# A change to a kernel

A Trainium2 kernel in raw Bass. Each change is traced through the code before it is run; then its result is given, and at the end why.

## The inputs

From the reference program:

~~~python
kernel_name = 'mk_conv_preact_d2_conv_nchw384_5fe62c'
_drawn_inputs = setup_inputs
def setup_inputs(seed: int = 0):
    np.random.seed(seed)
    _w = jnp.asarray
    def _rec_inputs():
        import jax
        import jax.numpy as jnp
        _gk = jax.random.key(seed)
        x = -0.0001836 + 1 * jax.random.normal(jax.random.fold_in(_gk, 1), (8, 384, 128, 128), jnp.float32)
        return x
    x = _rec_inputs()
    def _L0_conv_setup():
        import jax, jax.numpy as jnp
        import numpy as np
        from jax import lax
        C = 384
        key = jax.random.key(seed)
        k1, k2 = jax.random.split(key)
        x = jax.random.normal(k1, (16, C, 128, 128), dtype=jnp.float32)
        k = jax.random.normal(k2, (C, 1, 3, 3), dtype=jnp.float32)
        return {'x': x, 'k': k}
    _L0_conv_all = _L0_conv_setup()
    _L0_conv_in = {k: v for k, v in _L0_conv_all.items() if k in ('k', )}
    del _L0_conv_all
    def _L1_conv_setup():
        import jax, jax.numpy as jnp
        import numpy as np
        STRIDE = 1
        PAD = 3
        def _dwconv(x, w, stride, pad):
            C = x.shape[1]
            return jax.lax.conv_general_dilated(x, w, window_strides=(stride, stride), padding=[(pad, pad), (pad, pad)], dimension_numbers=('NCHW', 'OIHW', 'NCHW'), feature_group_count=C)
        key = jax.random.key(seed)
        k1, k2 = jax.random.split(key)
        x = jax.random.normal(k1, (16, 384, 64, 64), dtype=jnp.float32)
        k_sz = 7
        fan_out = 1 * k_sz * k_sz
        std = np.sqrt(2.0 / fan_out).astype(np.float32)
        weight = jax.random.normal(k2, (384, 1, k_sz, k_sz), dtype=jnp.float32) * std
        return {'x': x, 'weight': weight}
    _L1_conv_all = _L1_conv_setup()
    _L1_conv_in = {k: v for k, v in _L1_conv_all.items() if k in ('weight', )}
    del _L1_conv_all
    return {
        "x": x,
        "L0_conv_k": _L0_conv_in["k"],
        "L1_conv_weight": _L1_conv_in["weight"],
    }
def setup_inputs(seed=0):
    import zlib
    import numpy as np
    out = dict(_drawn_inputs(seed))
    spreads = {}
    factors = {}
    for name, (base, spread) in spreads.items():
        noise = np.random.default_rng([zlib.crc32(name.encode()), seed]).standard_normal(out[name].shape)
        drawn = base * np.exp(spread * noise) if base else spread * noise
        out[name] = jnp.asarray(drawn.astype(out[name].dtype))
    for name, factor in factors.items():
        out[name] = (out[name] * factor).astype(out[name].dtype)
    return out
~~~

## The kernel

This version passes the check below.

~~~python
from contextlib import ExitStack
import concourse.bass as bass
from concourse import mybir
F32, F16, BF16 = mybir.dt.float32, mybir.dt.float16, mybir.dt.bfloat16
ALU = mybir.AluOpType
ACT = mybir.ActivationFunctionType
AXX = mybir.AxisListType.X
P = 128
W = 128
GC = 12
NI = 4
CC = 4
CPU_ = GC // CC
RING = 4
BODY = RING * CPU_
AHEAD = 6
CONV2 = 4
K1, K2 = 3, 7
P1 = W + 4
O1 = 2
P2 = W + 4
O2 = 4
L1 = NI * P1
L2 = NI * P2 + 4
BL = 32
NB = P // BL
WIN = 42
HALO = 5
EDGE = 36
TERMS = 3
KW = TERMS * WIN
LANDED = 16 * TERMS * NB
CUT = 4
ZS, WS = 64.0, 256.0
EPS = 1e-5
Q = 32
QW = Q + K1 - 1
V1P = Q + QW - 1
V1 = V1P * K1 * 2
B1 = P * K1 * 2
R1 = QW * K1 * 2
V2P = WIN + BL - 1
V2 = V2P * K2
B2 = BL * K2
def conv_program(nc, x, k1_in, k2_in, out):
    G = x.shape[1] // GC
    HALVES = x.shape[0] // NI
    UNITS = G * HALVES
    NCH = UNITS * CPU_
    GCH = HALVES * CPU_
    assert HALVES == 2 and NCH % BODY == 0 and NCH >= 3 * BODY
    v1_all = nc.dram_tensor("v1_all", (G, GC * V1), F16, kind="Internal").ap()
    v2_all = nc.dram_tensor("v2_all", (G, 2 * GC * V2), F16, kind="Internal").ap()
    rows1 = nc.dram_tensor("rows1", (G * GC, Q, R1), F16, kind="Internal").ap()
    rows2 = nc.dram_tensor("rows2", (G, 2 * GC, WIN, B2), F16, kind="Internal").ap()
    with ExitStack() as ctx:
        def sb(name, shape, dt):
            return ctx.enter_context(nc.sbuf_tensor(name, shape, dt))
        def sem(name):
            return ctx.enter_context(nc.semaphore(name))
        X = sb("X", [P, RING, GC, NI, W], F32)
        H1 = sb("H1", [P, 2, 2, CC, L1], F16)
        H2 = sb("H2", [P, 2, 2, CC, L2], F16)
        BT = sb("BT", [P, 2, NB, CC, L2], F16)
        Z = sb("Z", [P, NI, CC * W], F32)
        DUMP = sb("DUMP", [P, 2, CC * W], BF16)
        BAND1 = sb("BAND1", [P, GC, B1], F16)
        BAND2 = sb("BAND2", [P, 2, GC, B2], F16)
        BN = sb("BN", [P, CPU_, NI, 6], F32)
        MQ1 = sb("MQ1", [P, NI, 2], F32)
        SS = sb("SS", [P, CPU_, NI, 2], F32)
        ST = sb("ST", [P, 2, NI, 2], F32)
        TMP = sb("TMP", [P, 2, 6, NI], F32)
        RB = sb("RB", [P, 2, 2, 2, NI], F32)
        SC = sb("SC", [P, 2, G], F32)
        ONES1 = sb("ONES1", [P, P], F32)
        ONES2 = sb("ONES2", [P, P], F32)
        PS = ctx.enter_context(nc.psum_tensor("PS", [P, 8, 512], F32))
        PA, PB = PS[:, 0:4, :], PS[:, 4:8, :]
        PST = PS[:, CC - 1, 0:CPU_ * 2 * NI]
        wk = X[0:G, RING - 1, :, :, :].rearrange("g b c d -> g (b c d)")
        v1_sb = wk[:, 0:GC * V1 // 2].bitcast(F16)
        at = [GC * V1 // 2]
        def work(n):
            at[0] += n
            assert at[0] <= GC * NI * W
            return wk[:, at[0] - n:at[0]]
        NW1, NW2 = GC * K1 * K1, GC * K2 * K2
        w1_sb, w1_t = work(NW1), work(NW1)
        w2_sb, rot_a, rot_b = work(NW2), work(NW2), work(NW2)
        w2_sum = work(NW2)
        mx = work(2)
        inv = work(2)
        diag = work(2 * G)
        onesg = work(P)
        bt2 = BT[0:G, :, :, :, :].rearrange("g a b c d -> g (a b c d)")
        v2_sb = bt2[:, 0:2 * GC * V2]
        taps_loaded = [sem("taps_loaded1"), sem("taps_loaded2")]
        zeroed = sem("zeroed")
        prep = [sem("prep1"), sem("prep2")]
        scales_summed = sem("scales_summed")
        vectors_stored = [sem("vectors_stored1"), sem("vectors_stored2")]
        blocks_zeroed = sem("blocks_zeroed")
        passed = sem("passed")
        x_loaded = [sem(f"x_loaded{r}") for r in range(BODY)]
        stored = [sem(f"stored{r}") for r in range(BODY)]
        gathered = [sem(f"gathered{q}") for q in range(2)]
        rows1_cut = [sem("rows1_cut_first"), sem("rows1_cut_rest")]
        rows2_cut = [sem("rows2_cut_first"), sem("rows2_cut_rest")]
        band1_loaded = [sem(f"band1_loaded{c}") for c in range(CPU_)]
        band2_loaded = [sem(f"band2_loaded{k}") for k in range(2)]
        bn_done = sem("bn_done")
        mq_ready = sem("mq_ready")
        fin = [sem("fin1"), sem("fin2")]
        summed = [sem("summed1"), sem("summed2")]
        root = [sem("root1"), sem("root2")]
        normed = [sem("normed1"), sem("normed2")]
        hi_done = [sem("hi_done1"), sem("hi_done2")]
        lo_done = [sem("lo_done1"), sem("lo_done2")]
        conv1_done, conv2_done = sem("conv1_done"), sem("conv2_done")
        y_done = sem("y_done")
        squared = sem("squared")
        out_done = sem("out_done")
        PREP = (3 + 3 + 2 * K1 + 1, 3 * (K2 + 1) + 3 + 3 + 2 * K2 + 1)
        FIN = 10
        def ring(n):
            return (n // CPU_) % RING
        def xs(n, img):
            c = n % CPU_
            return X[:, ring(n), c * CC:(c + 1) * CC, img, :]
        def flat32(tile):
            dims = " ".join("abcdef"[:len(tile.shape) - 1])
            return tile.rearrange(f"p {dims} -> p ({dims})").bitcast(F32)
        def part(H, n, which, img, off, pitch):
            return H[:, n % 2, which, :, off + img * pitch:off + img * pitch + W]
        def banks2(n):
            return PA if n in (NCH - CONV2, NCH - CONV2 + 2) else PB
        def walk(eng, slot):
            for t in range(-5, BODY):
                slot(t, lambda n: n)
            with eng.Fori(1, NCH // BODY - 1) as i:
                for t in range(BODY):
                    slot(t + BODY, lambda n: n - BODY + i * BODY)
            for t in range(NCH - BODY, NCH + 6):
                slot(t, lambda n: n)
        def wait_apart(eng, semaphore, value):
            eng.wait_ge(semaphore, value)
            if not isinstance(value, int):
                eng.sem_inc(passed, 1)
        def real(n):
            return 0 <= n < NCH
        block = ctx.enter_context(nc.Block())
        @block.sync
        def _(sp):
            sp.dma_start(w1_sb, k1_in.rearrange("(g c) o i j -> g (c o i j)", c=GC)).then_inc(taps_loaded[0], 16)
            sp.dma_start(w2_sb, k2_in.rearrange("(g c) o i j -> g (c o i j)", c=GC)).then_inc(taps_loaded[1], 16)
            def cut1(g0, g1):
                sp.dma_start(rows1[g0 * GC:g1 * GC],
                             bass.AP(v1_all.tensor, g0 * GC * V1 + (Q - 1) * 2 * K1,
                                     [[V1, (g1 - g0) * GC], [-2 * K1, Q], [1, R1]])).then_inc(rows1_cut[g0 > 0], 16)
            def cut2(g0, g1):
                sp.dma_start(rows2[g0:g1].rearrange("g c r k -> (g c) r k"),
                             bass.AP(v2_all.tensor, g0 * 2 * GC * V2 + (WIN - 1) * K2,
                                     [[V2, (g1 - g0) * 2 * GC], [-K2, WIN], [1, B2]])).then_inc(rows2_cut[g0 > 0], 16)
            def window(b):
                top = b * BL - HALO
                lo_row, hi_row = (0, EDGE) if b == 0 else (P - EDGE, P) if b == NB - 1 else (top, top + WIN)
                return lo_row, hi_row, lo_row - top
            def gather(n, k):
                q, which = n % 2, (0, 1, 0)[k]
                for b in (0, 2, 1, 3):
                    lo_row, hi_row, r0 = window(b)
                    first = TERMS * r0 + k
                    sp.dma_start(BT[first:first + TERMS * (hi_row - lo_row - 1) + 1:TERMS, q, b, :, :],
                                 H2[lo_row:hi_row, q, which, :, :]).then_inc(gathered[q], 16)
            def load(n, at):
                c, half = n % CPU_, (n // CPU_) % HALVES
                ch0 = (at(n - n % GCH) // GCH) * GC + c * CC
                for img in range(NI):
                    src = x[half * NI + img, bass.ds(ch0, CC), :, :].rearrange("c h w -> h c w")
                    sp.dma_start(xs(n, img), src).then_inc(x_loaded[n % BODY], 16)
            def slot(t, at):
                n = t + 2
                if real(n) and n % GCH < CPU_:
                    c = n % CPU_
                    g = at(n - c) // GCH
                    if n >= GCH:
                        if n == GCH:
                            sp.wait_ge(rows1_cut[1], 16)
                        wait_apart(sp, conv1_done, at(n) - CPU_ + 1)
                    elif n == 0:
                        sp.wait_ge(rows1_cut[0], 16)
                        sp.wait_ge(zeroed, 8)
                    for q in range(P // Q):
                        m0, m1 = max(q * Q - 1, 0), min((q + 1) * Q + 1, P)
                        k0 = (m0 - (q * Q - 1)) * 2 * K1
                        sp.dma_start(BAND1[q * Q:(q + 1) * Q, c * CC:(c + 1) * CC, m0 * 2 * K1:m1 * 2 * K1],
                                     rows1[bass.ds(g * GC + c * CC, CC), :, k0:k0 + (m1 - m0) * 2 * K1]
                                     .rearrange("c r k -> r c k")).then_inc(band1_loaded[c], 16)
                n = t
                if real(n) and n % GCH == 0:
                    g = at(n) // GCH
                    half = (n // GCH) % 2
                    if n == 0:
                        sp.wait_ge(prep[1], PREP[1])
                        sp.dma_start(v2_all, v2_sb).then_inc(vectors_stored[1], 16)
                        sp.wait_ge(vectors_stored[1], 16)
                        cut2(0, CUT)
                        sp.wait_ge(rows2_cut[0], 16)
                    elif n >= 2 * GCH:
                        if n == 2 * GCH:
                            sp.wait_ge(rows2_cut[1], (G // CUT - 1) * 16)
                        wait_apart(sp, conv2_done, at(n) - GCH)
                    for k, which in enumerate((0, 0, 1)):
                        sp.dma_start(BAND2[k:KW:TERMS, half, :, :],
                                     rows2[bass.ds(g, 1), which * GC:(which + 1) * GC, :, :]
                                     .rearrange("g c r k -> r (g c) k")).then_inc(band2_loaded[half], 16)
                if 0 < t < G // CUT:
                    cut2(t * CUT, (t + 1) * CUT)
                n = t + AHEAD
                if real(n) and n >= AHEAD - 3:
                    if n // CPU_ == RING - 1:
                        sp.wait_ge(vectors_stored[0], 16)
                        sp.wait_ge(vectors_stored[1], 16)
                        sp.wait_ge(scales_summed, 2)
                    if n >= BODY:
                        wait_apart(sp, stored[n % BODY], (at(n - n % BODY) // BODY) * (16 * NI))
                    load(n, at)
                n = t - 3
                if real(n):
                    if n < 2:
                        sp.wait_ge(blocks_zeroed, 1)
                    else:
                        wait_apart(sp, conv2_done, at(n) - 1)
                    wait_apart(sp, hi_done[1], NI * at(n) + NI)
                    gather(n, 0)
                    gather(n, 2)
                    wait_apart(sp, lo_done[1], NI * at(n) + NI)
                    gather(n, 1)
            for n in range(AHEAD - 3):
                load(n, lambda m: m)
            sp.wait_ge(prep[0], PREP[0])
            sp.dma_start(v1_all, v1_sb).then_inc(vectors_stored[0], 16)
            sp.wait_ge(vectors_stored[0], 16)
            cut1(0, 1)
            cut1(1, G)
            walk(sp, slot)
            for place in range(BODY):
                sp.wait_ge(stored[place], NCH // BODY * 16 * NI)
        @block.vector
        def _(dve):
            v = nc.vector
            done = [0, 0]
            w1v = w1_t.rearrange("g (c i j) -> g c i j", c=GC, i=K1)
            sq = lambda a: a.rearrange("g (c i j) -> g c i j", c=GC, i=K2)
            v1v = v1_sb.rearrange("g (c p j s) -> g c p j s", c=GC, p=V1P, j=K1)
            v2v = v2_sb.rearrange("g (s c p j) -> g s c p j", s=2, c=GC, p=V2P)
            def step(layer, ins):
                done[layer] += 1
                ins.then_inc(prep[layer], 1)
            def settle(layer):
                dve.wait_ge(prep[layer], done[layer])
            def add_rotations():
                prev = w2_sb
                for turn in range(3):
                    rot = (rot_a, rot_b, rot_a)[turn]
                    for i in range(K2):
                        step(1, v.tensor_copy(sq(rot)[:, :, i, :], sq(prev)[:, :, :, K2 - 1 - i]))
                    settle(1)
                    step(1, v.tensor_tensor(w2_sum, w2_sb if turn == 0 else w2_sum, rot, ALU.add))
                    settle(1)
                    prev = rot
            def prepare(layer):
                w, t, wt = ((w1_sb, w1_t, w1_t), (w2_sum, rot_b, rot_b))[layer]
                m, r = mx[:, layer:layer + 1], inv[:, layer:layer + 1]
                step(layer, v.tensor_scalar(t, w, -1.0, None, ALU.mult))
                settle(layer)
                step(layer, v.tensor_tensor(t, t, w, ALU.max))
                settle(layer)
                step(layer, v.reduce_max(m, t, AXX))
                settle(layer)
                step(layer, v.tensor_scalar(m, m, 1e-30, None, ALU.max))
                settle(layer)
                step(layer, v.reciprocal(r, m))
                settle(layer)
                step(layer, v.tensor_scalar(wt, w, r, WS, ALU.mult, ALU.mult))
                d = diag[:, layer * G:(layer + 1) * G]
                dve.wait_ge(zeroed, 4)
                step(layer, v.tensor_scalar(d, d, m, None, ALU.mult))
                settle(layer)
                if layer == 0:
                    rows = [(v1v[:, :, Q + 1 - dy, :, 0], v1v[:, :, Q + 1 - dy, :, 1], w1v[:, :, dy, :])
                            for dy in range(K1)]
                else:
                    rows = [(v2v[:, 0, :, WIN - K1 - dy, :], v2v[:, 1, :, WIN - K1 - dy, :], sq(wt)[:, :, dy, :])
                            for dy in range(K2)]
                    dve.wait_ge(zeroed, 11)
                for hi, lo, taps in rows:
                    step(layer, v.tensor_copy(hi, taps))
                settle(layer)
                for hi, lo, taps in rows:
                    step(layer, v.tensor_tensor(lo, taps, hi, ALU.subtract))
                assert done[layer] == PREP[layer]
            def take_scales(layer):
                dve.wait_ge(scales_summed, layer + 1)
                step(layer, v.tensor_scalar(SC[:, layer, :], PS[:, 7, layer * G:(layer + 1) * G],
                                            (1.0, 0.25)[layer] / (ZS * WS), None, ALU.mult))
                settle(layer)
            dve.wait_ge(taps_loaded[0], 16)
            prepare(0)
            take_scales(0)
            def finish(layer, u0, u):
                f, tmp, rb = fin[layer], TMP[:, layer], RB[:, layer, u0 % 2]
                mean, msq = ST[:, layer, :, 0], ST[:, layer, :, 1]
                steps = [0]
                def nxt(ins, wait=True):
                    steps[0] += 1
                    ins.then_inc(f, 1)
                    if wait:
                        dve.wait_ge(f, u * FIN + steps[0])
                dve.wait_ge(summed[layer], u + 1)
                if layer == 0:
                    nxt(v.tensor_copy(ST[:, 0, :, :], PST[:, 0:2 * NI].rearrange("p (i s) -> p i s", s=2)))
                else:
                    nxt(v.tensor_reduce(ST[:, 1, :, :], PST.rearrange("p (c i s) -> p i s c", c=CPU_, s=2), AXX,
                                        ALU.add))
                nxt(v.tensor_tensor(tmp[:, 0], mean, mean, ALU.mult))
                nxt(v.tensor_tensor(tmp[:, 1], msq, tmp[:, 0], ALU.subtract))
                nxt(v.tensor_scalar(tmp[:, 2], tmp[:, 1], 0.0, EPS, ALU.max, ALU.add))
                dve.wait_ge(root[layer], u + 1)
                nxt(v.reciprocal(tmp[:, 4], tmp[:, 3]))
                nxt(v.tensor_tensor(tmp[:, 0], tmp[:, 2], tmp[:, 4], ALU.mult))
                nxt(v.tensor_tensor(tmp[:, 1], tmp[:, 0], tmp[:, 4], ALU.mult))
                nxt(v.tensor_scalar(tmp[:, 5], tmp[:, 1], -0.5, 1.5, ALU.mult, ALU.add))
                nxt(v.scalar_tensor_tensor(rb[:, 0], tmp[:, 4], ZS, tmp[:, 5], ALU.mult, ALU.mult))
                nxt(v.scalar_tensor_tensor(rb[:, 1], mean, -1.0, rb[:, 0], ALU.mult, ALU.mult))
                assert steps[0] == FIN
            def add_conv2(n, at):
                if real(n):
                    c = n % CPU_
                    g = at(n - n % GCH) // GCH
                    dve.wait_ge(conv2_done, at(n) + 1)
                    y = X[:, ring(n), c * CC:(c + 1) * CC, :, :].rearrange("p c i w -> p (c i w)")
                    v.scalar_tensor_tensor(y, banks2(n).rearrange("p b w -> p (b w)"),
                                           SC[:, 1, bass.ds(g, 1)], y, ALU.mult, ALU.add).then_inc(out_done, 1)
            def slot(t, at):
                n = t - 3
                if real(n) and n % CPU_ == 0:
                    finish(1, n // CPU_, at(n) // CPU_)
                n = t + 1
                if real(n) and n % CPU_ == 0:
                    finish(0, n // CPU_, at(n) // CPU_)
                if t == 1:
                    take_scales(1)
                if t <= NCH:
                    add_conv2(t - 5, at)
                n = t - 3
                if real(n):
                    for img in range(NI):
                        m = NI * at(n) + img
                        dve.wait_ge(normed[1], m + 1)
                        dve.wait_ge(hi_done[1], m + 1)
                        v.tensor_tensor(part(H2, n, 1, img, O2, P2),
                                        Z[:, img, :].rearrange("p (c w) -> p c w", c=CC),
                                        part(H2, n, 0, img, O2, P2), ALU.subtract).then_inc(lo_done[1], 1)
                n = t + 4
                if real(n):
                    c = n % CPU_
                    dve.wait_ge(x_loaded[n % BODY], (at(n - n % BODY) // BODY + 1) * (16 * NI))
                    for img in range(NI):
                        v.bn_stats(BN[:, c, img, :], xs(n, img)).then_inc(bn_done, 1)
                    if c == CPU_ - 1:
                        wait_apart(dve, bn_done, NI * at(n) + NI)
                        u = at(n - c) // CPU_
                        for img in range(NI):
                            v.bn_aggr(MQ1[:, img, :], BN[:, :, img, :]).then_inc(mq_ready, 1)
                        dve.wait_ge(mq_ready, u * (NI + 2) + NI)
                        v.tensor_tensor(TMP[:, 0, 0], MQ1[:, :, 0], MQ1[:, :, 0], ALU.mult).then_inc(mq_ready, 1)
                        dve.wait_ge(mq_ready, u * (NI + 2) + NI + 1)
                        v.tensor_tensor(MQ1[:, :, 1], MQ1[:, :, 1], TMP[:, 0, 0], ALU.add).then_inc(mq_ready, 1)
                n = t
                if real(n):
                    c = n % CPU_
                    g = at(n - n % GCH) // GCH
                    dve.wait_ge(conv1_done, at(n) + 1)
                    for img in range(NI):
                        v.scalar_tensor_tensor(xs(n, img), PA[:, :, img * W:(img + 1) * W],
                                               SC[:, 0, bass.ds(g, 1)], xs(n, img), ALU.mult, ALU.add,
                                               accum_out=SS[:, c, img, 0:1]).then_inc(y_done, 1)
                if t > NCH:
                    add_conv2(t - 5, at)
                if t == -1:
                    dve.wait_ge(taps_loaded[1], 16)
                    add_rotations()
                if t == 0:
                    prepare(1)
            walk(dve, slot)
        @block.scalar
        def _(act):
            def normalise2(n, at):
                m = NI * at(n)
                rb = RB[:, 1, (n // CPU_) % 2]
                for img in range(NI):
                    if real(n + 3):
                        act.wait_ge(lo_done[0], m + 3 * NI + img + 1)
                    else:
                        act.wait_ge(lo_done[1], m - NI + img + 1)
                    nc.scalar.activation(Z[:, img, :].rearrange("p (c w) -> p c w", c=CC), xs(n, img),
                                         ACT.Identity, bias=rb[:, 1, img:img + 1],
                                         scale=rb[:, 0, img:img + 1]).then_inc(normed[1], 1)
            def normalise1(n, img, at):
                m = NI * at(n)
                rb = RB[:, 0, (n // CPU_) % 2]
                if img == 0:
                    if n == 0:
                        act.wait_ge(zeroed, 9)
                    if n >= 2:
                        wait_apart(act, conv1_done, at(n) - 1)
                if real(n - 4):
                    act.wait_ge(lo_done[1], m - 4 * NI + img + 1)
                elif n > 0:
                    act.wait_ge(lo_done[0], m - NI + img + 1)
                nc.scalar.activation(part(H1, n, 0, img, O1, P1), xs(n, img), ACT.Identity,
                                     bias=rb[:, 1, img:img + 1],
                                     scale=rb[:, 0, img:img + 1]).then_inc(hi_done[0], 1)
                nc.scalar.activation(Z[:, img, :].rearrange("p (c w) -> p c w", c=CC), xs(n, img),
                                     ACT.Identity, bias=rb[:, 1, img:img + 1],
                                     scale=rb[:, 0, img:img + 1]).then_inc(normed[0], 1)
            def store(n, img, at):
                c, half = n % CPU_, (n // CPU_) % HALVES
                ch0 = (at(n - n % GCH) // GCH) * GC + c * CC
                if img == 0:
                    wait_apart(act, out_done, at(n) + 1)
                dst = out[half * NI + img, bass.ds(ch0, CC), :, :].rearrange("c h w -> h c w")
                act.dma_start(dst, xs(n, img)).then_inc(stored[n % BODY], 16)
            def take_root(layer, u):
                act.wait_ge(fin[layer], u * FIN + 4)
                nc.scalar.activation(TMP[:, layer, 3], TMP[:, layer, 2], ACT.Sqrt).then_inc(root[layer], 1)
            def square(n, at):
                for img in range(NI):
                    act.wait_ge(y_done, NI * at(n) + img + 1)
                    if n > 0 or img >= 2:
                        act.wait_ge(squared, NI * at(n) + img - 1)
                    nc.scalar.activation(DUMP[:, img % 2].rearrange("p (c w) -> p c w", c=CC), xs(n, img), ACT.Square,
                                         accum_out=SS[:, n % CPU_, img, 1:2]).then_inc(squared, 1)
            def slot(t, at):
                n = t - 3
                if real(n) and n % CPU_ == 0:
                    take_root(1, at(n) // CPU_)
                n = t + 1
                if real(n) and n % CPU_ == 0:
                    take_root(0, at(n) // CPU_)
                n = t - 3
                if real(n):
                    if n % CPU_ == 0:
                        act.wait_ge(fin[1], (at(n) // CPU_) * FIN + FIN)
                    normalise2(n, at)
                n = t + 1
                if real(n) and n % CPU_ == 0:
                    act.wait_ge(fin[0], (at(n) // CPU_) * FIN + FIN)
                for img in range(NI):
                    if real(t + 1):
                        normalise1(t + 1, img, at)
                    if real(t - 5):
                        store(t - 5, img, at)
                if real(t):
                    square(t, at)
            walk(act, slot)
        @block.gpsimd
        def _(pool):
            g = nc.gpsimd
            g.memset(v1_sb.bitcast(F32), 0.0).then_inc(zeroed, 1)
            g.memset(diag, 0.0).then_inc(zeroed, 1)
            pool.wait_ge(zeroed, 2)
            for k in range(2):
                d = diag[:, k * G:(k + 1) * G]
                g.affine_select(out=d, in_=d, compare_op=ALU.not_equal, fill=1.0, base=0, pattern=[[-1, G]],
                                channel_multiplier=1).then_inc(zeroed, 1)
            g.memset(onesg, 1.0).then_inc(zeroed, 1)
            g.memset(ONES1[:], 1.0 / P).then_inc(zeroed, 1)
            g.memset(ONES2[:], 1.0 / (GC * P * W)).then_inc(zeroed, 1)
            for whole in (BAND1[:], H1[:]):
                g.memset(flat32(whole), 0.0).then_inc(zeroed, 1)
            for whole in (H2[:], v2_sb):
                g.memset(flat32(whole), 0.0).then_inc(zeroed, 1)
            pool.wait_ge(zeroed, 11)
            def high_parts2(n, at):
                u = at(n - n % CPU_) // CPU_
                wait_apart(pool, fin[1], u * FIN + FIN)
                if n >= 2:
                    wait_apart(pool, gathered[n % 2], ((at(n) - n % 2) // 2) * LANDED)
                rb = RB[:, 1, (n // CPU_) % 2]
                for img in range(NI):
                    g.tensor_scalar(part(H2, n, 0, img, O2, P2), xs(n, img), rb[:, 0, img:img + 1],
                                    rb[:, 1, img:img + 1], ALU.mult, ALU.add).then_inc(hi_done[1], 1)
            def low_parts1(n, at):
                for img in range(NI):
                    wait_apart(pool, normed[0], NI * at(n) + img + 1)
                    wait_apart(pool, hi_done[0], NI * at(n) + img + 1)
                    g.tensor_tensor(part(H1, n, 1, img, O1, P1), Z[:, img, :].rearrange("p (c w) -> p c w", c=CC),
                                    part(H1, n, 0, img, O1, P1), ALU.subtract).then_inc(lo_done[0], 1)
            def slot(t, at):
                if real(t - 3):
                    high_parts2(t - 3, at)
                if real(t + 1):
                    low_parts1(t + 1, at)
                if t == 1:
                    pool.wait_ge(vectors_stored[1], 16)
                    g.memset(flat32(BT[:]), 0.0).then_inc(blocks_zeroed, 1)
            walk(pool, slot)
        @block.tensor
        def _(pe):
            mm = nc.tensor.matmul
            def spread_scales(layer):
                pe.wait_ge(prep[layer], PREP[layer])
                at = slice(layer * G, (layer + 1) * G)
                mm(PS[:, 7, at], onesg, diag[:, at], start=True, stop=True).then_inc(scales_summed, 1)
                pe.wait_ge(prep[layer], PREP[layer] + 1)
            pe.wait_ge(zeroed, 7)
            spread_scales(0)
            def sums(t, at):
                u = t - 2
                if real(u) and u % CPU_ == 0:
                    pe.wait_ge(squared, NI * at(u) + NI * CPU_)
                    pe.wait_ge(y_done, NI * at(u) + NI * CPU_)
                    mm(PST, ONES2[:], SS[:].rearrange("p c i s -> p (c i s)"), start=True,
                       stop=True).then_inc(summed[1], 1)
                u = t + 2
                if real(u) and u % CPU_ == 0:
                    pe.wait_ge(mq_ready, (at(u) // CPU_ + 1) * (NI + 2))
                    if real(t):
                        pe.wait_ge(y_done, NI * at(t) + NI)
                    mm(PST[:, 0:2 * NI], ONES1[:], MQ1[:].rearrange("p i s -> p (i s)"), start=True,
                       stop=True).then_inc(summed[0], 1)
            def copied(t, at):
                if real(t - 3) and (t - 3) % CPU_ == 0:
                    pe.wait_ge(fin[1], (at(t - 3) // CPU_) * FIN + 1)
                if real(t + 1) and (t + 1) % CPU_ == 0:
                    pe.wait_ge(fin[0], (at(t + 1) // CPU_) * FIN + 1)
            def slot(t, at):
                n = t
                for ch in range(CC):
                    if not real(n):
                        continue
                    c = n % CPU_
                    if ch == 0:
                        pe.wait_ge(band1_loaded[c], (at(n - n % GCH) // GCH) * 64 + 64)
                        pe.wait_ge(lo_done[0], NI * at(n) + NI)
                        if n >= 1:
                            pe.wait_ge(y_done, NI * at(n))
                    if ch == CC - 1:
                        copied(t, at)
                    band = BAND1[:, c * CC + ch, :].rearrange("p (m j s) -> p j s m", m=P, j=K1)
                    k = 0
                    for j in range(K1):
                        for which, ws in ((0, 0), (1, 0), (0, 1)):
                            data = H1[:, n % 2, which, ch, :].rearrange("p (i q) -> p i q", i=NI)
                            last = mm(PA[:, ch, :], band[:, j, ws, :], data[:, :, O1 - 1 + j:O1 - 1 + j + W],
                                      start=k == 0, stop=k == 3 * K1 - 1)
                            k += 1
                    if ch == CC - 1:
                        last.then_inc(conv1_done, 1)
                if t == 1:
                    spread_scales(1)
                n = t - 4
                if real(n):
                    c = n % CPU_
                    half = (n // GCH) % 2
                    pe.wait_ge(band2_loaded[half], (at(n - n % BODY) // BODY + 1) * (16 * TERMS))
                    pe.wait_ge(gathered[n % 2], ((at(n) - n % 2) // 2 + 1) * LANDED)
                    if n == NCH - CONV2:
                        pe.wait_ge(y_done, NI * NCH)
                    elif n > NCH - CONV2:
                        pe.wait_ge(out_done, n - 1)
                    elif n >= 1:
                        pe.wait_ge(out_done, at(n))
                    for ch in range(CC):
                        if ch == CC - 1 and n == NCH - CONV2:
                            copied(t, at)
                        band = BAND2[0:KW, half, c * CC + ch, :].rearrange("p (m j) -> p j m", m=BL)
                        for j in range(K2):
                            for b in range(NB):
                                rows = BT[0:KW, n % 2, b, ch, O2 - K2 // 2 + j:]
                                rows = bass.AP(rows.tensor, rows.offset, [rows.ap[0], [P2, NI], [1, W]])
                                last = mm(banks2(n)[b * BL:(b + 1) * BL, ch, :], band[:, j, :],
                                          rows, start=j == 0, stop=j == K2 - 1, tile_position=(0, b * BL))
                    last.then_inc(conv2_done, 1)
                sums(t, at)
            walk(pe, slot)
def kernel(**inputs):
    import numpy as _np
    import concourse.bacc as _bacc
    from concourse import mybir as _mybir
    from concourse.bass_utils import run_bass_kernel_spmd as _run
    nc = _bacc.Bacc("TRN2", target_bir_lowering=False, num_devices=1)
    arrays, args = {}, []
    for name in ("x", "L0_conv_k", "L1_conv_weight"):
        a = _np.ascontiguousarray(inputs[name])
        arrays[f"in_{name}"] = a
        args.append(nc.dram_tensor(f"in_{name}", a.shape, _mybir.dt.from_np(a.dtype), kind="ExternalInput").ap())
    shape = tuple(inputs["x"].shape)
    args.append(nc.dram_tensor("out_y", shape, _mybir.dt.float32, kind="ExternalOutput").ap())
    conv_program(nc, *args)
    r = _run(nc, [arrays], core_ids=[0])
    return r.results[0]["out_y"]
~~~

## The check

Each version is built for the chip and then run in the instruction-level simulator with its race detector on. The run must end, and the outputs must be finite and agree with the reference within bounds. A version can fail by a data race, a semaphore race, a deadlock, NaN or inf, wrong values, a read of memory that it has not written, or a refusal by the build. The simulator fills memory that was never written with NaN and refuses most reads of bytes that still belong to an earlier tile. The race detector takes semaphore waits and drains, with what follows from them, as order. Queue order serves between TensorE's matmuls and transposes, except in the row-tile case below; on another engine it does not order a compute instruction's write after an earlier compute instruction's read, whatever the distance. It also counts as data races, when nothing orders them, two engines on one PSUM bank and 32-partition quadrant, reads included; two matmuls from different row tiles of one tiling mode into one bank and quadrant; and two Pool instructions in which different Q7 cores both read or both write the same 16 partitions, the cores being counted from each operand's start partition. A wait on an engine's compute instruction covers its earlier compute instructions. Most reads of SBUF or PSUM bytes last written under another tensor's name are refused, padding included.

## Change 1, to the kernel above

~~~diff
--- before.py
+++ after.py
@@ -26,10 +26,10 @@
 NB = P // BL
 WIN = 42
 HALO = 5
-EDGE = 36
 TERMS = 3
 KW = TERMS * WIN
-LANDED = 16 * TERMS * NB
+LANDED = 16 * TERMS
+ROWS = P + 2 * HALO
 CUT = 4
 ZS, WS = 64.0, 256.0
 EPS = 1e-5
@@ -53,6 +53,7 @@
     v2_all = nc.dram_tensor("v2_all", (G, 2 * GC * V2), F16, kind="Internal").ap()
     rows1 = nc.dram_tensor("rows1", (G * GC, Q, R1), F16, kind="Internal").ap()
     rows2 = nc.dram_tensor("rows2", (G, 2 * GC, WIN, B2), F16, kind="Internal").ap()
+    staged = nc.dram_tensor("staged", (2, 2, ROWS, CC * L2), F16, kind="Internal").ap()
     with ExitStack() as ctx:
         def sb(name, shape, dt):
             return ctx.enter_context(nc.sbuf_tensor(name, shape, dt))
@@ -100,10 +101,12 @@
         prep = [sem("prep1"), sem("prep2")]
         scales_summed = sem("scales_summed")
         vectors_stored = [sem("vectors_stored1"), sem("vectors_stored2")]
-        blocks_zeroed = sem("blocks_zeroed")
         passed = sem("passed")
         x_loaded = [sem(f"x_loaded{r}") for r in range(BODY)]
         stored = [sem(f"stored{r}") for r in range(BODY)]
+        high_staged = [sem(f"high_staged{q}") for q in range(2)]
+        low_staged = [sem(f"low_staged{q}") for q in range(2)]
+        halo_zeroed = sem("halo_zeroed")
         gathered = [sem(f"gathered{q}") for q in range(2)]
         rows1_cut = [sem("rows1_cut_first"), sem("rows1_cut_rest")]
         rows2_cut = [sem("rows2_cut_first"), sem("rows2_cut_rest")]
@@ -162,17 +165,16 @@
                 sp.dma_start(rows2[g0:g1].rearrange("g c r k -> (g c) r k"),
                              bass.AP(v2_all.tensor, g0 * 2 * GC * V2 + (WIN - 1) * K2,
                                      [[V2, (g1 - g0) * 2 * GC], [-K2, WIN], [1, B2]])).then_inc(rows2_cut[g0 > 0], 16)
-            def window(b):
-                top = b * BL - HALO
-                lo_row, hi_row = (0, EDGE) if b == 0 else (P - EDGE, P) if b == NB - 1 else (top, top + WIN)
-                return lo_row, hi_row, lo_row - top
+            def stage(n, which, done):
+                q = n % 2
+                sp.dma_start(staged[q, which, HALO:HALO + P, :],
+                             H2[:, q, which, :, :].rearrange("p c l -> p (c l)")).then_inc(done[q], 16)
             def gather(n, k):
                 q, which = n % 2, (0, 1, 0)[k]
-                for b in (0, 2, 1, 3):
-                    lo_row, hi_row, r0 = window(b)
-                    first = TERMS * r0 + k
-                    sp.dma_start(BT[first:first + TERMS * (hi_row - lo_row - 1) + 1:TERMS, q, b, :, :],
-                                 H2[lo_row:hi_row, q, which, :, :]).then_inc(gathered[q], 16)
+                rows = staged[q, which, 0:WIN, :]
+                rows = bass.AP(rows.tensor, rows.offset, [[CC * L2, WIN], [BL * CC * L2, NB], [1, CC * L2]])
+                sp.dma_start(BT[k:KW:TERMS, q, :, :, :].rearrange("p b c l -> p b (c l)"),
+                             rows).then_inc(gathered[q], 16)
             def load(n, at):
                 c, half = n % CPU_, (n // CPU_) % HALVES
                 ch0 = (at(n - n % GCH) // GCH) * GC + c * CC
@@ -228,14 +230,21 @@
                     load(n, at)
                 n = t - 3
                 if real(n):
-                    if n < 2:
-                        sp.wait_ge(blocks_zeroed, 1)
+                    q, turn = n % 2, (at(n) - n % 2) // 2
+                    if n >= 2:
+                        wait_apart(sp, gathered[q], turn * LANDED)
                     else:
+                        sp.wait_ge(halo_zeroed, 64)
+                    wait_apart(sp, hi_done[1], NI * at(n) + NI)
+                    stage(n, 0, high_staged)
+                    wait_apart(sp, lo_done[1], NI * at(n) + NI)
+                    stage(n, 1, low_staged)
+                    if n >= 2:
                         wait_apart(sp, conv2_done, at(n) - 1)
-                    wait_apart(sp, hi_done[1], NI * at(n) + NI)
+                    wait_apart(sp, high_staged[q], turn * 16 + 16)
                     gather(n, 0)
                     gather(n, 2)
-                    wait_apart(sp, lo_done[1], NI * at(n) + NI)
+                    wait_apart(sp, low_staged[q], turn * 16 + 16)
                     gather(n, 1)
             for n in range(AHEAD - 3):
                 load(n, lambda m: m)
@@ -244,6 +253,12 @@
             sp.wait_ge(vectors_stored[0], 16)
             cut1(0, 1)
             cut1(1, G)
+            sp.wait_ge(zeroed, 9)
+            for rows in (slice(0, HALO), slice(HALO + P, ROWS)):
+                for q in range(2):
+                    sp.dma_start(staged[q, :, rows, :].rearrange("s r l -> r s l"),
+                                 H1[0:HALO].rearrange("p a s c l -> p (a s c l)")[:, 0:2 * CC * L2]
+                                 .rearrange("p (s l) -> p s l", s=2)).then_inc(halo_zeroed, 16)
             walk(sp, slot)
             for place in range(BODY):
                 sp.wait_ge(stored[place], NCH // BODY * 16 * NI)
@@ -488,7 +503,8 @@
                 u = at(n - n % CPU_) // CPU_
                 wait_apart(pool, fin[1], u * FIN + FIN)
                 if n >= 2:
-                    wait_apart(pool, gathered[n % 2], ((at(n) - n % 2) // 2) * LANDED)
+                    wait_apart(pool, high_staged[n % 2], ((at(n) - n % 2) // 2) * 16)
+                    wait_apart(pool, low_staged[n % 2], ((at(n) - n % 2) // 2) * 16)
                 rb = RB[:, 1, (n // CPU_) % 2]
                 for img in range(NI):
                     g.tensor_scalar(part(H2, n, 0, img, O2, P2), xs(n, img), rb[:, 0, img:img + 1],
@@ -504,9 +520,6 @@
                     high_parts2(t - 3, at)
                 if real(t + 1):
                     low_parts1(t + 1, at)
-                if t == 1:
-                    pool.wait_ge(vectors_stored[1], 16)
-                    g.memset(flat32(BT[:]), 0.0).then_inc(blocks_zeroed, 1)
             walk(pool, slot)
         @block.tensor
         def _(pe):
~~~

### Trace

1. The diff, hunk by hunk.
   - Constants: `EDGE` goes, `LANDED` drops from 192 to 48, `ROWS` = 138 is new.
   - A DRAM tensor `staged` (2, 2, 138, CC*L2 = 2128) F16 is added.
   - Semaphores: `blocks_zeroed` goes; `high_staged[2]`, `low_staged[2]` and `halo_zeroed` come.
   - `window` and the four-block `gather` become `stage` (H2 to `staged`) and a one-DMA `gather` (`staged` to BT).
   - SP's slot for n = t-3 gets new waits.
   - The SP preamble gets four halo DMAs that read H1.
   - Pool's `high_parts2` waits on the staged semaphores, and Pool's memset of BT goes.

2. Indices of `gather`. Block b formerly began at row 32b-5; `staged` holds H2 row p at p+5, so the block starts at staged row 32b. The source AP is `[[CC * L2, WIN], [BL * CC * L2, NB], [1, CC * L2]]`, that is [42, 4, 2128]. The highest row is 96+41 = 137 of 138. The destination `BT[k:KW:TERMS, q, :, :, :]` is 42 partitions (k, k+3, ... k+123), then 4 blocks, then 2128 elements. The partition step stays in dim 0 and shapes agree. Three k values fill partitions 0..125, exactly the KW rows that conv2 reads.

3. Is BT still written everywhere without the memset? Each gather writes all 42 rows of each of the 4 blocks, with the full 2128 elements, so edge rows come from the halo rows of `staged`. Padding columns come from H2, zeroed by Pool (`zeroed` 10) before Pool's first `hi_done`. BT also holds `v2_sb` on partitions 0..G-1. SP waits `vectors_stored[1]` at t=0, before the first gather at t=3. That covers the DMA's read of those bytes, and `prep[1]` covers the DVE writes. The memset's disappearance does no harm.

4. The counts. `gather` now issues one DMA per k, three per n: 48 = `LANDED`. PE waits `(turn+1)*LANDED`: for n=0, 48; n=2, 96; n=190, 96*48. SP waits `gathered[q], turn * LANDED` before `stage(n)` overwrites `staged[q]`: for n=2, 48, the whole of gather(0). `high_staged` and `low_staged` each get 16 per turn, waited at turn*16+16. No two DMAs on one staged semaphore are in flight together, since SP waits for each before the next turn. For `gathered`, turn t+1 starts only after 48 per turn has landed, so partial counts cannot mix.

5. H2 reuse. `high_parts2(n)` waits `high_staged` and `low_staged` at turn*16; for n=2 that is 16 each, so both reads of H2[q=0] have landed. DVE writes H2 low parts after `hi_done[1]` of the same image, which follows Pool's wait. So H2 overwrites are ordered behind the stage reads.

6. BT reuse. For n>=2 SP keeps `wait_apart(sp, conv2_done, at(n) - 1)`, placed after both stage issues and before gather. For n=2 this is 1, conv2 of n=0, the last reader of BT[q=0]. Closed. A deadlock? conv2(n-2) needs gather(n-2), issued earlier on SP, and `out_done`, which does not need SP's slot for n. The `lo_done` wait ahead of the high gather delays but needs only Pool, ACT and DVE work; nothing there waits for gather(n).

7. The halo DMAs: `sp.wait_ge(zeroed, 9)`, then four DMAs from `H1[0:HALO]`. Counting Pool's increments: v1_sb 1, diag 2, two selects 4, onesg 5, ONES1 6, ONES2 7, BAND1 8, H1 9. So the source is written and zero at that point. The source is `[:, 0:2 * CC * L2]` = 4256 elements of H1's 2*2*4*528 = 8448, in bounds. The destination is [5, 2, 2128], matching. Four times 16 = 64, as `sp.wait_ge(halo_zeroed, 64)` at t=3 says. The writes to `staged` therefore precede the first gather.

8. The source's other side: who next writes H1[0:5], elements 0..4255? One H1 parity is 2*4*528 = 4224 elements, so the read covers all of parity 0 and the first 32 elements of parity 1. ACT's `normalise1(0, img)` at t=-1 writes `part(H1, 0, 0, img, O1, P1)` on all 128 partitions: from element 2 on, inside the read region. Is that write held until the halo reads have landed?

9. Its waits in ACT: `act.wait_ge(zeroed, 9)` for n=0, which is the very value that releases the halo DMAs rather than their end; `real(n - 4)` and `n > 0` are both false; before it `fin[0]` at 4 and then at 10. Following `fin[0]`: DVE `finish(0, 0)` waits `summed[0]` 1; PE's sums at t=-2 wait `mq_ready` 6; DVE's bn_stats for n=0,1,2 wait `x_loaded[0..2]`. Those loads are issued by `for n in range(AHEAD - 3)`, ahead of the halo DMAs on SP. `prep[0]`, `scales_summed` and `zeroed` come from DVE, PE and Pool. None of these waits follows a halo DMA.

10. Could another wait help indirectly? `halo_zeroed` is waited only by SP at t=3. `x_loaded[3]`, which SP issues in the walk after the halo DMAs, is read by DVE at t=-1 only after `finish(0, 0)`. `band1_loaded` gates PE's conv1(0), which comes after ACT's write. So ACT's write to H1 has no order against SP's DMA read of the same bytes. Pool's `low_parts1(0)` writes H1[:, 0, 1] after `normed[0]` and `hi_done[0]`, equally unordered against the halo reads; n=1's high part also touches the first 32 elements of parity 1.

11. Does any rule of the engines supply the order? The Trainium skill, on DMA, says that the ordering available is the completion semaphore, whose full increment means that the data has landed. ACT, on another queue, waits on no such semaphore. Timing may usually let the halo reads go first, as bn_stats over three chunks takes long, while SP waits on the v1 store; but that is not order.

12. Weighing. The staging path, its counts, H2, BT and `staged` reuse close in steps 2 to 6. The halo source does not: a DMA read of H1 runs beside ACT's first writes to it, on every schedule without an ordering wait. If timing went badly, the halo could also hold nonzero values, but the unordered access is met first. The forecast is a data race between the halo DMAs' read of H1 and `normalise1(0, ...)`.

Verdict before the run: it fails with a data race (chance of passing: 5 in 100).

### Result

The version failed with a data race.

~~~text
RaceCondition: Single-core race (core 0)
WRITE(H1) without proper synchronization with prior op READ(H1) that updates halo_zeroed to 64, but this WRITE only waited on halo_zeroed >= 0. The prior op is SDMA packets on HWDGE queue of SP (qSPDynamicHW) engines 0,1,2,3,4 (#20 on engine 0).
Prior Instruction I-75 :  SP DMACopy out=[dt.float16@staged_set+870352:[[2128, 5], [293664, 2], [1, 2128]]] in=[dt.float16@H1_set:[[8448, 5], [2128, 2], [1, 2128]]] queue=qSPDynamicHW mode=Copy oob_is_err=True cce_op=AluOpType.bypass single_packet=False ant_dge_precooked=True  update:S[halo_zeroed]+=16
Current Instruction I-3293 : ACT Activation wait:S[zeroed]>=9 out=[dt.float16@H1_set+2:[[8448, 128], [528, 4], [1, 128]]] in=[dt.float32@X_set:[[24576, 128], [512, 4], [1, 128]], dt.float32@RB_set+4:[[32, 128], [1, 1]], dt.float32@RB_set:[[32, 128], [1, 1]], 0] func=ActivationFunctionType.Identity  update:S[hi_done1]++1
~~~

## Trying a fix

Steps 8 to 10 found this. I-75 is a halo DMA reading H1, the last of four, raising `halo_zeroed` to 64; I-3293 is ACT's `normalise1(0, ...)` write, waiting only on `zeroed` 9. ACT must wait for `halo_zeroed` 64 before its first H1 write.

~~~diff
--- before.py
+++ after.py
@@ -430,4 +430,5 @@
                     if n == 0:
                         act.wait_ge(zeroed, 9)
+                        act.wait_ge(halo_zeroed, 64)
                     if n >= 2:
                         wait_apart(act, conv1_done, at(n) - 1)
~~~

Four DMAs give exactly 64, so all halo reads land before ACT's first H1 write. Pool's low parts follow through `hi_done[0]`, and ACT's later writes follow in its queue. No cycle appears: SP issues these DMAs before its walk, needing only Pool's memsets and the first DVE preparation, neither of which waits on ACT. The counts for `staged`, H2 and BT close on paper; a fault in that first-run path remains the main risk. Chance of passing: 88 in 100.

The patched version passed the check.

The run confirms that ordering ACT's first H1 write behind all four halo DMAs closes the race; the patched version was not run on a chip. The patch cures the fault and keeps staging whole. It gives up overlap of those DMAs with that write. A DVE wait before its first `fin[0]` increment would also serve. "waiting only on `zeroed` 9" is false: ACT waited on `fin[0]` too. "needing only" omits SP's wait on `vectors_stored[0]`.

## Why change 1 failed

The deciding rule is the Trainium skill's page on DMA: only the full completion increment shows that a DMA is done. Before change 1 no DMA read H1, so ACT's wait for the memset was enough. A chip is exposed too: if ACT's write lands first, halo rows carry activations instead of zeros. How often that timing occurs was not measured.

The trace in hindsight. Steps 8 to 10 decided it. One figure in step 10 is false: "n=1's high part also touches the first 32 elements of parity 1". Writes begin at `O1` = 2, so of the 32 elements read there (4256 - 4224) it touches 30. Step 10 also says that SP waits `halo_zeroed` only at t=3; the branch for n < 2 waits it again at t=4, which orders nothing for ACT. Step 6's "needs only Pool, ACT and DVE work" is false too: in the same DVE slot, up to t = NCH, `add_conv2(t - 5, at)` comes before the low parts and waits for `conv2_done` of n-2, which is TensorE work; of the gathers, that needs none later than gather(n-2), so the absence of a deadlock stands. Step 11's "may usually let the halo reads go first" is a guess about timing. Pool's H1 writes, named in step 10 as equally unordered, are the same fault; in the patched version they follow ACT's through `hi_done[0]`. Its pass also settles the doubts on staging, BT and counts in the simulator.

To carry over. When a DMA borrows a zeroed working buffer as its source, check that every later write of those bytes is ordered after the DMA's full completion, by its own wait or through another engine's, as well as that the DMA is ordered after the memset.
